# A change to a kernel

A Trainium2 kernel in raw Bass. Each change is traced through the code before it is run; then its result is given, and at the end why.

## The inputs

From the reference program:

~~~python
kernel_name = 'mk_decoder_preln_d1_seqx_r4_b651c7'
~~~

The reference program's inputs, by name, type and shape:

~~~text
x: float32 [8, 256, 256]
ctx_1024: float32 [8, 256, 256]
L0_attn_Wq: float32 [256, 256]
L0_attn_bq: float32 [256]
L0_attn_Wk: float32 [256, 256]
L0_attn_bk: float32 [256]
L0_attn_Wv: float32 [256, 256]
L0_attn_bv: float32 [256]
L0_attn_Wo: float32 [256, 256]
L0_attn_bo: float32 [256]
L0_xattn_wq_w: float32 [256, 256]
L0_xattn_wq_b: float32 [256]
L0_xattn_wk_w: float32 [256, 256]
L0_xattn_wk_b: float32 [256]
L0_xattn_wv_w: float32 [256, 256]
L0_xattn_wv_b: float32 [256]
L0_xattn_wc_w: float32 [256, 256]
L0_xattn_wc_b: float32 [256]
L0_ffn_Wr: float32 [256, 8]
L0_ffn_br: float32 [8]
L0_ffn_W1: float32 [8, 256, 1024]
L0_ffn_b1: float32 [8, 1024]
L0_ffn_W2: float32 [8, 1024, 256]
L0_ffn_b2: float32 [8, 256]
~~~

## The kernel

This version passes the check below. Parts that the changes do not touch are left out, as marked.

~~~python
from contextlib import ExitStack
import numpy as np
import concourse.bass as bass
from concourse import mybir
F32 = mybir.dt.float32
F16 = mybir.dt.float16
I32 = mybir.dt.int32
U32 = mybir.dt.uint32
ALU = mybir.AluOpType
ACT = mybir.ActivationFunctionType
AX = mybir.AxisListType
P = 128
BATCH, SEQ, D = 8, 256, 256
H, DH = 16, 16
KD = D // P
# ... lines 16 to 28 left out
SCALE = float(DH) ** -0.5
# ... lines 30 to 49 left out
    before = np.concatenate([e[None, :] < e[:, None], e[None, :] <= e[:, None]])
# ... lines 51 to 64 left out
def build(nc, x, ctxT, w_qkv, b_qkv, w_o, b_o, wx_q, wx_k, wx_v, wx_c, bx_q, bx_k, bx_v, bx_c,
          wr, br, w1, b1, w2, b2, cos, sin, cumsum_m, ident, rank_m, route_c, spare_x, spare_rows, rows, out):
    with ExitStack() as ctx:
# ... lines 68 to 70 left out
        def sem(name):
            return ctx.enter_context(nc.semaphore(name))
# ... lines 73 to 98 left out
        XC = 4 * P
        NC = TOKENS // XC
# ... lines 101 to 105 left out
        kv = sb("kv", [P, NC, KD, XC])
        weights_in = [*staged, *(kv[:, c].rearrange("p k s -> p (k s)") for c in range(2))]
# ... lines 108 to 138 left out
        k_relu = [early[:, NC + 2 + i] for i in range(2)]
# ... lines 140 to 178 left out
        bounds_of = sb("bounds_of", [P, 2 * E, E])
        bounds = sb("bounds", [P, 2 * E])
        place_of = sb("place_of", [P, NT, E])
        oh_place = sb("oh_place", [P, TOP, NT, E])
        place = sb("place", [P, TOP * NT])
        place_i = sb("place_i", [P, TOP * NT], I32)
        block_i = sb("block_i", [P, TOP * NT], I32)
        block_f = sb("block_f", [P, TOP * NT])
        pos = sb("pos", [P, TOP * NT])
        gate_parts = sb("gate_parts", [P, 2, TOP * NT], F16)
        table = sb("table", [P, TOP * NT, 3, NB], F16)
        reached = sb("reached", [P, NB + 1, E])
        owner = sb("owner", [P, NB + 1])
        spare_ids = sb("spare_ids", [P, NB])
        pos_oh = [X[:, i * 4 * P:(i + 1) * 4 * P].bitcast(F16).rearrange("p (j q) -> p j q", q=P) for i in range(TOP * NT // 8)]
        routing.close()
        scope = late
        hid = [sb(f"hid{i}", [P, KF, P]) for i in range(2)]
        hid_hi = [sb(f"hid_hi{i}", [P, KF, P], F16) for i in range(2)]
        hid_lo = [sb(f"hid_lo{i}", [P, KF, P], F16) for i in range(2)]
        gated_b2 = [sb(f"gated_b2{i}", [P, D]) for i in range(2)]
        y = [sb(f"y{i}", [P, D]) for i in range(2)]
        late.close()
        scope = ctx
        sb("before_w2", [P, (NC + 3) * KD * XC + 3 * TC * D + TC * (E + 2 * 8)])
        W2 = sb("W2", [P, E, KF, 2, D], F16)
        w1_now = [X[:, i * KD * DFF:(i + 1) * KD * DFF].bitcast(F16).rearrange("p (k h n) -> p k h n", k=KD, h=2) for i in range(2)]
        def const(name):
            at_, n = RC_AT[name]
            return route_sb[:, at_:at_ + n]
        s1_ps = ctx.enter_context(nc.psum_tensor("s1_ps", [P, 512], F32))
        s2_ps = [ctx.enter_context(nc.psum_tensor(f"s2_ps{i}", [P, 512], F32)) for i in range(2)]
        o_ps = ctx.enter_context(nc.psum_tensor("o_ps", [P, 512], F32))
        s_ps = [ctx.enter_context(nc.psum_tensor(f"s_ps{i}", [P, 4, SEQ], F32)) for i in range(2)]
        s_halves = [s_ps[i][:, 2 * j:2 * j + 2, :].rearrange("p h s -> p (h s)") for i in range(2) for j in range(2)]
        key_ps = [s_halves[0:2], s_halves[2:4]]
        x_ps = [s1_ps[:, :], s2_ps[0][:, :], s2_ps[1][:, :], *s_halves]
        rank_ps = s2_ps[0][:, 0:(NT + 1) * E].rearrange("p (t e) -> p t e", e=E)
        table_ps = s2_ps[1][:, 0:3 * NB]
        xgT_ps = [bank[:, 0:D].bitcast(F16).rearrange("p (h k s) -> p h k s", h=2, k=KD) for bank in (s1_ps, o_ps)]
        hid_ps = [s_ps[i][:, :, :].rearrange("p h s -> p (h s)").rearrange("p (m s) -> p m s", s=P) for i in range(2)]
        y_ps = [bank[:, 0:D] for bank in s2_ps]
        x0_loaded = sem("x0_loaded")
        x_loaded = sem("x_loaded")
        wqkv_loaded = sem("wqkv_loaded")
        wo_loaded = sem("wo_loaded")
        cross_loaded = sem("cross_loaded")
        stacks_cleared = sem("stacks_cleared")
        consts_set = sem("consts_set")
        half_set = sem("half_set")
        keys_cleared = sem("keys_cleared")
        id16_ready = sem("id16_ready")
        ln_stats = sem("ln_stats")
        ln_mv = sem("ln_mv")
        var_ready = sem("var_ready")
        guess_ready = sem("guess_ready")
        newton_step = sem("newton_step")
        ln_rstd = sem("ln_rstd")
        xn_ready = sem("xn_ready")
        s1_done = sem("s1_done")
        s1_moved = sem("s1_moved")
        v_ready = sem("v_ready")
        s2_done = sem("s2_done")
        s2_moved = [sem(f"s2_moved{i}") for i in range(2)]
        rot_c_ready = sem("rot_c_ready")
        rot_s_ready = sem("rot_s_ready")
        roped_ready = sem("roped_ready")
        hi_ready = sem("hi_ready")
        lo_ready = sem("lo_ready")
        even_kT_moved = sem("even_kT_moved")
        negm_ready = sem("negm_ready")
        xb_ready = sem("xb_ready")
        scores_ready = sem("scores_ready")
        exp_done = sem("exp_done")
        pv_done = sem("pv_done")
        o_scaled = sem("o_scaled")
        oT_ready = sem("oT_ready")
        rsums_ready = sem("rsums_ready")
        o_moved = sem("o_moved")
        wo_done = sem("wo_done")
# ... lines 259 to 264 stand in the diff
        x_done = sem("x_done")
        x_moved = [sem(f"x_moved{i}") for i in range(len(x_ps))]
        keys_loaded = sem("keys_loaded")
        ctx_loaded = [sem(f"ctx_loaded{i}") for i in range(NC)]
        xc_ready = sem("xc_ready")
        xc_normed = sem("xc_normed")
        x3_normed = sem("x3_normed")
        k_heads_ready = sem("k_heads_ready")
        ratio_ready = sem("ratio_ready")
        q_heads_ready = sem("q_heads_ready")
        mixed_ready = sem("mixed_ready")
        x3_high = sem("x3_high")
        x3_low = sem("x3_low")
        rows_stored = sem("rows_stored")
        x_stored = sem("x_stored")
        spare_stored = sem("spare_stored")
        best_found = sem("best_found")
        best_kept = sem("best_kept")
        route_loaded = sem("route_loaded")
        b2_loaded = sem("b2_loaded")
        gap_ready = sem("gap_ready")
        gap_exp = sem("gap_exp")
        choices_ready = sem("choices_ready")
        ranks_done = sem("ranks_done")
        routed = sem("routed")
        gates_split = sem("gates_split")
        table_ready = sem("table_ready")
        high_gates = sem("high_gates")
        pos_ready = sem("pos_ready")
        table_done = sem("table_done")
        experts_ready = sem("experts_ready")
        ids_ready = sem("ids_ready")
        ids_copied = sem("ids_copied")
        xg_transposed = [sem(f"xg_transposed{i}") for i in range(2)]
        first_xg_transposed = sem("first_xg_transposed")
        xgT_moved = sem("xgT_moved")
        first_done = sem("first_done")
        gelu_done = sem("gelu_done")
        hi_split = sem("hi_split")
        lo_split = sem("lo_split")
        second_done = sem("second_done")
        gated_b2_ready = sem("gated_b2_ready")
        y_ready = sem("y_ready")
        added = sem("added")
        w1_copied = sem("w1_copied")
        gathered = [sem(f"gathered{i}") for i in range(2)]
        w_loaded = [sem(f"w_loaded{i}") for i in range(4)]
        w_scaled = sem("w_scaled")
        w_high = sem("w_high")
        w_low = sem("w_low")
        second_low_dve = sem("second_low_dve")
        X_ORDER = [("xT", 0, 0, 0), ("xT", 0, 1, 0), ("q", 0, 0, 0), ("q", 0, 1, 0), ("xT", 1, 0, 0), ("xT", 1, 1, 0),
                   ("q", 1, 0, 0), ("q", 1, 1, 0), ("xT", 2, 0, 1), ("xT", 2, 1, 2), ("wc", 0, 0, 0), ("wc", 0, 1, 1),
                   ("q", 2, 0, 2), ("q", 2, 1, 0), ("wc", 1, 0, 1), ("wc", 1, 1, 2), ("x3T", 0, 0, 0), ("x3T", 0, 1, 1),
                   ("xT", 3, 0, 3), ("xT", 3, 1, 4), ("logits", 0, 0, 5), ("q", 3, 0, 6), ("q", 3, 1, 2), ("wc", 2, 0, 0),
                   ("wc", 2, 1, 1), ("xT", 4, 0, 3), ("xT", 4, 1, 4), ("q", 4, 0, 5), ("q", 4, 1, 6), ("x3T", 1, 0, 2),
                   ("x3T", 1, 1, 0), ("wc", 3, 0, 1), ("logits", 1, 0, 3), ("wc", 4, 0, 4), ("x3T", 2, 0, 5),
                   ("x3T", 2, 1, 6), ("logits", 2, 0, 2), ("x3T", 3, 0, 0), ("x3T", 3, 1, 1), ("logits", 3, 0, 3),
                   ("x3T", 4, 0, 4), ("x3T", 4, 1, 5), ("logits", 4, 0, 6)]
        def x_use(what, c, part=0):
            n = [u[:3] for u in X_ORDER].index((what, c, part))
            bank = X_ORDER[n][3]
            return n, bank, sum(u[3] == bank for u in X_ORDER[:n])
        def x_arrived(eng, what, c, part=0):
            n, bank, _ = x_use(what, c, part)
            eng.wait_ge(x_done, n + 1)
            return x_ps[bank], x_moved[bank]
        def x_left(eng, what, c, part=0):
            _, bank, before = x_use(what, c, part)
            eng.wait_ge(x_moved[bank], before + 1)
        LN_ORDER = [(2, 0), (2, 1), (2, 2), (2, 3), (3, 0), (3, 1), (2, 4), (3, 2), (3, 3), (3, 4)]
        def ln_use(which, c):
            n = LN_ORDER.index((which, c))
            base, before = n % LN_SETS * 4, sum(PIECES[p][1] for _, p in LN_ORDER[:n])
            return n, before, slice(base, base + PIECES[c][1])
        def tiles_to(c):
            return sum(PIECES[c])
        def beside(c):
            n = PIECES[c][1]
            return slice(n, 2 * n) if c == NP - 1 else slice(0, n)
# ... lines 345 to 360 left out
        def mixture(c, m):
            first, n = PIECES[c]
            return kv[:, first // TC, m, first % TC * P:(first % TC + n) * P]
# ... lines 364 to 522 left out
        def _(pool):
            nc.gpsimd.memset(minus_half[:, :], -0.5).then_inc(half_set, 1)
            pool.wait_ge(half_set, 1)
            def inverse_deviation(n, stats_done, of):
# ... lines 527 to 530 left out
                nc.gpsimd.tensor_scalar(var_eps[:, c], mv[:, of, 1], EPS, None, ALU.add).then_inc(var_ready, 1)
# ... lines 532 to 534 left out
                nc.gpsimd.tensor_tensor(newton[:, 0, c], guess[:, c], guess[:, c], ALU.mult).then_inc(newton_step, 1)
                pool.wait_ge(newton_step, 3 * n + 1)
                nc.gpsimd.tensor_tensor(newton[:, 1, c], newton[:, 0, c], var_eps[:, c], ALU.mult).then_inc(newton_step, 1)
                pool.wait_ge(half_set, 1)
                pool.wait_ge(newton_step, halved)
                nc.gpsimd.tensor_scalar(newton[:, 2, c], newton[:, 1, c], -0.5, 1.5, ALU.mult, ALU.add).then_inc(newton_step, 1)
                pool.wait_ge(newton_step, 3 * n + 3)
                nc.gpsimd.tensor_tensor(rstd[:, of], guess[:, c], newton[:, 2, c], ALU.mult).then_inc(ln_rstd, 1)
            def values(b, o):
# ... lines 544 to 547 left out
                nc.gpsimd.tensor_tensor(v1[o][:, :, :, 0:DH], v_raw[:, :, :].rearrange("p t (h d) -> p t h d", d=DH),
                                        bqkv_sb[:, 2 * D:].rearrange("p (h d) -> p h d", d=DH).unsqueeze(1)
                                        .to_broadcast([P, T, H, DH]), ALU.add).then_inc(v_ready, 1)
# ... lines 551 to 557 left out
            def add_output_bias(b):
# ... lines 559 to 561 left out
                nc.gpsimd.tensor_tensor(rows, rows, bo_sb[:, :].unsqueeze(1).to_broadcast([P, T, D]),
                                        ALU.add).then_inc(xb_ready, 1)
            def rotate(b, t):
                pool.wait_ge(s1_moved, S1_USES * b + U_QK[t] + 1)
                nc.gpsimd.tensor_tensor(
                    rot_c[:, t, :].rearrange("p (h d) -> p h d", d=DH),
                    qk[:, t, :].rearrange("p (h d) -> p h d", d=DH),
                    cos_sb[:, t, :].unsqueeze(1).to_broadcast([P, 2 * H, DH]), ALU.mult).then_inc(rot_c_ready, 1)
                pool.wait_ge(rot_c_ready, T * b + t + 1)
                pool.wait_ge(rot_s_ready, T * b + t + 1)
                nc.gpsimd.tensor_tensor(roped[:, t, :], rot_c[:, t, :], rot_s[:, t, :], ALU.add).then_inc(roped_ready, 1)
# ... lines 573 to 581 left out
            def shift(b, o, t):
# ... lines 583 to 587 left out
                nc.gpsimd.tensor_scalar(q_stack[o][:, t, :, ROW_MAX], mx[:, t, :], -1.0, None,
                                        ALU.mult).then_inc(negm_ready, 1)
            def ratios(c):
                for m in range(KD):
                    pool.wait_ge(cum_moved, KD * c + m + 1)
                    nc.gpsimd.tensor_tensor(kv[:, c, m, :], k_exp[c % 2][:, m, :], kv[:, c, m, :],
                                            ALU.mult).then_inc(ratio_ready, 1)
# ... lines 595 to 597 left out
            def add_cross_bias(c):
                pool.wait_ge(cross_loaded, CROSS_LOADS)
                pool.wait_ge(xc_normed, tiles_to(c))
                nc.gpsimd.tensor_tensor(chunk_rows(c), chunk_rows(c), bxc_sb[:, :].unsqueeze(1).to_broadcast([P, PIECES[c][1], D]),
                                        ALU.add).then_inc(xc_ready, 1)
            def mix(c):
                for m in range(KD):
                    pool.wait_ge(q_heads_ready, KD * c + m + 1)
                    nc.gpsimd.tensor_tensor(mixture(c, m), q_exp[:, m, tokens_beside(c)], mixture(c, m),
                                            ALU.mult).then_inc(mixed_ready, 1)
# ... lines 608 to 714 left out
            def gate_b2(i, o):
# ... lines 716 to 719 left out
                nc.gpsimd.tensor_tensor(gated_b2[o][:, :].unsqueeze(1), b2_sb[:, bass.ds(e, 1), :],
                                        block_gates[:, bass.ds(i, 1)].unsqueeze(2).to_broadcast([P, 1, D]),
                                        ALU.mult).then_inc(gated_b2_ready, 1)
            def add(i, o, copies):
                nc.gpsimd.tensor_copy(add_ids[o][:, :], block_rows[:, bass.ds(i, 1)]).then_inc(ids_copied, 1)
                copied, have, before = at(pool, copies + 1), at(pool, i + 1), at(pool, 16 * i)
                pool.wait_ge(half_set, 1)
                pool.wait_ge(ids_copied, copied)
                pool.wait_ge(y_ready, have)
                pool.wait_ge(added, before)
                nc.gpsimd.indirect_dma_start(out, bass.IndirectOffsetOnAxis(ap=add_ids[o][:, :], axis=0), y[o][:, :], None,
                                             compute_op=ALU.add).then_inc(added, 16)
            def block_step(two, o, ahead, e):
                i = 2 * two + o
                if ahead >= 3:
                    gather(i + 3, 1 - o, two + 1 + o, 3 + 2 * i)
                if isinstance(i, int) and i == 0:
                    pool.wait_ge(b2_loaded, 16)
                    pool.wait_ge(ids_ready, 3)
                gate_b2(i, o)
                add(i, o, 2 * i + 4 if ahead >= 3 else i + NB)
            for i in range(3):
                gather(i, i % 2, i // 2, i)
            blocks_in_turn(pool, block_step)
        @block.scalar
        def _(act):
            act.wait_ge(x0_loaded, 32)
            nc.scalar.copy(id16[:, :], id_sb[:, :]).then_inc(id16_ready, 1)
            def move_xnT(b):
                act.wait_ge(s1_done, S1_USES * b + U_XNT + 1)
                nc.scalar.copy(xnT[:, :, :], s1_ps[:, :].rearrange("p (k s) -> p k s", k=KD)).then_inc(s1_moved, 1)
            def move_v(b, t):
                act.wait_ge(s1_done, S1_USES * b + U_V[t] + 1)
                if t == 0 and (not isinstance(b, int) or b >= 1):
                    act.wait_ge(v_ready, b)
                nc.scalar.copy(v_raw[:, t, :], s1_ps[:, 0:D]).then_inc(s1_moved, 1)
            def high_parts(b, o, t):
                act.wait_ge(roped_ready, T * b + t + 1)
                heads = roped[:, t, :].rearrange("p (w h d) -> p w h d", w=2, d=DH)
                for w, dst in ((0, q_stack[o][:, t, :, 0:32].rearrange("p h (r d) -> p h r d", d=DH)),
                               (1, k_stack[:, t, :, :].rearrange("p h (r d) -> p h r d", d=DH)[:, :, 0:4:3, :])):
                    nc.scalar.copy(dst, heads[:, w].unsqueeze(2).to_broadcast([P, H, 2, DH])).then_inc(hi_ready, 1)
            def move_even_kT(b, o, r):
                bank, _ = s2_slot(b, U_KT[r])
                act.wait_ge(s2_done, S2_USES * b + U_KT[r] + 1)
                src = s2_ps[bank][:, :].bitcast(F16).rearrange("p (a s) -> p a s", s=SEQ)
                dst = kT[o][:, 8 * r:8 * r + 8, :].rearrange("p (a two) s -> p a two s", two=2)
                nc.scalar.copy(dst[0:64, :, 0, :], src[0:64]).then_inc(even_kT_moved, 1)
            def move_qmT(b, o, t):
                bank, _ = s2_slot(b, U_RT[t])
                act.wait_ge(s2_done, S2_USES * b + U_RT[t] + 1)
                src = s2_ps[bank][:, :].bitcast(F16).rearrange("p (a s) -> p a s", s=P)
                nc.scalar.copy(qmT[:, :, t * P:(t + 1) * P], src).then_inc(s2_moved[bank], 1)
            def exponentials(b, g):
                act.wait_ge(scores_ready, GROUPS * b + g + 1)
                if g >= 2:
                    act.wait_ge(pv_done, GROUPS * b + g - 1)
                nc.scalar.activation(probs[g % 2][:, :, :], s_ps[g % 2][:, :, :], ACT.Exp,
                                     scale=SCALE).then_inc(exp_done, 1)
            def first_layer(b, k):
                act.wait_ge(w_loaded[k], 16 * b + 16)
                nc.scalar.activation(staged[k][:, :], staged[k][:, :], ACT.Copy, scale=WSCALE).then_inc(w_scaled, 1)
                scaled = at(act, 2 * b + k + 1)
                act.wait_ge(consts_set, 3)
                act.wait_ge(w_scaled, scaled)
                nc.scalar.copy(W1[:, bass.ds(b, 1), k, 0, :], staged[k][:, :].unsqueeze(1)).then_inc(w_high, 1)
            def second_layer(u):
                place = second_place(u)
                high = second_half(W2[:, :, :, 0, :], u)
                act.wait_ge(w_loaded[place], 16 * second_loads(u))
                if u in DVE_HALVES:
                    nc.scalar.activation(high, loaded_half(u), ACT.Copy, scale=WSCALE).then_inc(w_high, 1)
                else:
                    nc.scalar.activation(loaded_half(u), loaded_half(u), ACT.Copy, scale=WSCALE).then_inc(w_scaled, 1)
                    act.wait_ge(w_scaled, 2 * E + pool_halves(u) + 1)
                    nc.scalar.copy(high, loaded_half(u)).then_inc(w_high, 1)
            def elu_parts(src, bias, exp, relu):
                nc.scalar.activation(exp, src, ACT.Exp, bias=bias)
                return nc.scalar.activation(relu, src, ACT.Relu, bias=bias)
            def key_parts(c):
                for m in range(KD):
                    act.wait_ge(k_done, KD * c + m + 1)
# ... lines 802 to 807 stand in the diff
                    if c == 0 and k == 0:
                        act.wait_ge(lo_ready, 3 * T * BATCH)
                    nc.scalar.copy(xT[:, k, tokens_beside(c)], src[:, 0:PIECES[c][1] * P]).then_inc(moved, 1)
            def query_parts(c):
                act.wait_ge(cross_loaded, CROSS_LOADS)
                for m in range(KD):
                    src, moved = x_arrived(act, "q", c, m)
                    if c > 0:
                        act.wait_ge(mixed_ready, KD * c)
                    elu_parts(src[:, 0:PIECES[c][1] * P], bxq_sb[:, m:m + 1], q_exp[:, m, tokens_beside(c)], q_relu[:, m, tokens_beside(c)]).then_inc(moved, 1)
            def move_x3T(c):
                for k in range(KD):
                    src, moved = x_arrived(act, "x3T", c, k)
                    if c > 0 and k == 0:
                        x_arrived(act, "logits", c - 1)
                    nc.scalar.copy(x3T[:, k, tokens_beside(c)], src[:, 0:PIECES[c][1] * P]).then_inc(moved, 1)
            def high_rows(c):
                act.wait_ge(x3_normed, tiles_to(c))
                if c == NC - 2:
                    act.wait_ge(q_heads_ready, KD * NP)
                elif c > 0:
                    act.wait_ge(rows_stored, 16 * min(c, NC - 2))
                nc.scalar.copy(row_parts(c)[:, :, 0:D], normalised(3, c)).then_inc(x3_high, 1)
            def step(j, o, stages, also):
                def probabilities(*groups):
                    for g in groups:
                        if stages[2]:
                            exponentials(j, g)
                        also(g + 1)
                also(0)
                if stages[0]:
                    move_xnT(j + 2)
                if stages[1]:
                    move_even_kT(j + 1, 1 - o, 1)
                probabilities(0, 1)
                if stages[0]:
                    first_layer(j + 2, 0)
                probabilities(2, 3, 4)
                if stages[0]:
                    high_parts(j + 2, o, 0)
                probabilities(5, 6, 7)
                if stages[0]:
                    high_parts(j + 2, o, 1)
                if stages[1]:
                    move_qmT(j + 1, 1 - o, 0)
                if stages[0]:
                    move_v(j + 2, 0)
                    move_v(j + 2, 1)
                also(9)
                if stages[0]:
                    first_layer(j + 2, 1)
                if stages[1]:
                    move_qmT(j + 1, 1 - o, 1)
                if stages[0]:
                    move_even_kT(j + 2, o, 0)
                also(10)
            def first_keys(n):
                if n == 1:
# ... lines 866 to 876 stand in the diff
                if n == 5:
                    query_parts(0)
                if n == 8:
                    move_xT(1)
                if n == 10:
                    query_parts(1)
            def last_mixing(n):
                if n == 2:
                    move_xT(2)
                if n == 4:
                    act.wait_ge(v_ready, BATCH)
                    second_layer(0)
                if n == 5:
                    second_layer(1)
                if n == 6:
                    query_parts(2)
                if n == 9:
                    move_x3T(0)
                if n == 10:
                    high_rows(0)
                    second_layer(2)
            act.wait_ge(consts_set, 3)
            iterations(act, step, (first_keys, last_keys), (first_mixing, last_mixing))
            act.wait_ge(o_moved, 1 + O_USES * BATCH)
            move_xT(3)
            query_parts(3)
            move_xT(4)
            second_layer(3)
            query_parts(4)
            move_x3T(1)
            high_rows(1)
            second_layer(4)
            move_x3T(2)
            high_rows(2)
            move_x3T(3)
            high_rows(3)
            move_x3T(4)
            high_rows(4)
            second_layer(5)
            act.wait_ge(gap_ready, 1)
            nc.scalar.activation(v_exp[:, :], v_gap[:, :], ACT.Exp).then_inc(gap_exp, 1)
            for u in range(6, 2 * E):
                second_layer(u)
            nc.scalar.activation(gelu_table[:, :], b1_sb[:, 0:1], ACT.Gelu_apprx_tanh)
            act.wait_ge(experts_ready, 2)
            def hidden(i, o):
                e = act.value_load(block_expert[0:1, bass.ds(i, 1)], min_val=0, max_val=E - 1)
                for m in range(KF):
                    have = at(act, 2 * i + m // (KF // 2) + 1)
                    split = at(act, 2 * i - 2)
                    act.wait_ge(consts_set, 3)
                    act.wait_ge(first_done, have)
                    if m == 0 and (not isinstance(i, int) or i >= 2):
                        act.wait_ge(lo_split, split)
                    nc.scalar.activation(hid[o][:, m, :], hid_ps[o][:, m, :], ACT.Gelu_apprx_tanh,
                                         bias=b1_sb[:, bass.ds(e * KF + m, 1)], scale=1 / WSCALE).then_inc(gelu_done, 1)
            def block_step(two, o, ahead, e):
                if ahead >= 1:
                    hidden(2 * two + o + 1, 1 - o)
            hidden(0, 0)
            blocks_in_turn(act, block_step)
        @block.vector
        def _(dve):
            def statistics(b):
                rows = seq_rows(b)
                if not isinstance(b, int) or b > 0:
                    dve.wait_ge(x_loaded, 16)
                for t in range(T):
                    nc.vector.bn_stats(stats[:, t, :], rows[:, t, :]).then_inc(ln_stats, 1)
                for t in range(T):
                    have = at(dve, T * b + t + 1)
                    dve.wait_ge(x0_loaded, 32)
                    dve.wait_ge(ln_stats, have)
                    nc.vector.bn_aggr(mv[:, t, :], stats[:, t, :]).then_inc(ln_mv, 1)
            def normalise(b):
                rows = seq_rows(b)
                dve.wait_ge(ln_rstd, b + 1)
                for t in range(T):
                    nc.vector.tensor_scalar(xn[:, t, :], rows[:, t, :], mv[:, t, 0:1], rstd[:, t:t + 1],
                                            ALU.subtract, ALU.mult).then_inc(xn_ready, 1)
            def add_bias(b, t):
                dve.wait_ge(s1_done, S1_USES * b + U_QK[t] + 1)
                nc.vector.tensor_tensor(qk[:, t, :], s1_ps[:, :], bqkv_sb[:, 0:2 * D], ALU.add).then_inc(s1_moved, 1)
            def rotate_swapped(b, t):
                dve.wait_ge(s1_moved, S1_USES * b + U_QK[t] + 1)
                src = qk[:, t, :].rearrange("p (h two e) -> p h two e", two=2, e=DH // 2)
                dst = rot_s[:, t, :].rearrange("p (h two e) -> p h two e", two=2, e=DH // 2)
                sn = sin_sb[:, t, :].rearrange("p (two e) -> p two e", two=2)
                for half in range(2):
                    last = nc.vector.tensor_tensor(
                        dst[:, :, half, :], src[:, :, 1 - half, :],
                        sn[:, half, :].unsqueeze(1).to_broadcast([P, 2 * H, DH // 2]), ALU.mult)
                last.then_inc(rot_s_ready, 1)
            def move_qT(b, r):
                bank, _ = s2_slot(b, U_QT[r])
                dve.wait_ge(s2_done, S2_USES * b + U_QT[r] + 1)
                src = s2_ps[bank][:, :].bitcast(F16).rearrange("p (a s) -> p a s", s=SEQ)
                nc.vector.tensor_copy(qT[:, 4 * r:4 * r + 4, :], src).then_inc(s2_moved[bank], 1)
            def move_odd_kT(b, o, r):
                bank, _ = s2_slot(b, U_KT[r])
                dve.wait_ge(s2_done, S2_USES * b + U_KT[r] + 1)
                src = s2_ps[bank][:, :].bitcast(F16).rearrange("p (a s) -> p a s", s=SEQ)
                dst = kT[o][:, 8 * r:8 * r + 8, :].rearrange("p (a two) s -> p a two s", two=2)
                nc.vector.tensor_copy(dst[64:128, :, 1, :], src[64:128]).then_inc(s2_moved[bank], 1)
            def maxima(b, first, count):
                for g in range(first, first + count):
                    t, pair = divmod(g, PAIRS)
                    bank, _ = s2_slot(b, U_SC[g])
                    dve.wait_ge(s2_done, S2_USES * b + U_SC[g] + 1)
                    nc.vector.reduce_max(mx[:, t, 2 * pair:2 * pair + 2],
                                         s2_ps[bank][:, :].rearrange("p (h s) -> p h s", h=2), AX.X).then_inc(s2_moved[bank], 1)
            def divide(b, half):
                dve.wait_ge(pv_done, GROUPS * b + 4 * half + 4)
                if half > 0:
                    dve.wait_ge(oT_ready, 2 * b + half)
                nc.vector.transpose(o_rows[:, :, :].rearrange("p c r -> p (c r)"), o_ps[:, :]).then_inc(o_moved, 1)
                dve.wait_ge(o_moved, 1 + O_USES * b + half + 1)
                nc.vector.reciprocal(rsums[:, :], o_rows[:, :, DH]).then_inc(rsums_ready, 1)
                dve.wait_ge(rsums_ready, 2 * b + half + 1)
                nc.vector.tensor_tensor(o_rows[:, :, 0:DH], o_rows[:, :, 0:DH],
                                        rsums[:, :].unsqueeze(2).to_broadcast([P, 2 * SEQ // 32, DH]),
                                        ALU.mult).then_inc(o_scaled, 1)
                dve.wait_ge(o_scaled, 2 * b + half + 1)
                nc.vector.transpose(oT[:, 2 * half:2 * half + 2, :].rearrange("p q s -> p (q s)"),
                                    o_rows[:, :, :].rearrange("p c r -> p (c r)")).then_inc(oT_ready, 1)
            def residual(b):
                dve.wait_ge(wo_done, b + 1)
                dve.wait_ge(xb_ready, b + 1)
                rows = seq_rows(b)
                nc.vector.tensor_tensor(rows, o_ps[:, :].rearrange("p (t d) -> p t d", t=T), rows,
                                        ALU.add).then_inc(o_moved, 1)
            def second_low(u):
                dve.wait_ge(w_high, 2 * E + u + 1)
                nc.vector.scalar_tensor_tensor(second_half(W2[:, :, :, 1, :], u), loaded_half(u), WSCALE,
                                               second_half(W2[:, :, :, 0, :], u), ALU.mult,
                                               ALU.subtract).then_inc(second_low_dve, 1)
            def key_heads(c):
                for m in range(KD):
                    dve.wait_ge(k_moved, KD * c + m + 1)
# ... lines 1016 to 1023 stand in the diff
                    dve.wait_ge(ratio_ready, KD * c + m + 1)
                    nc.vector.scalar_tensor_tensor(kv[:, c, m, :], key_ps[c % 2][m], bxv_sb[:, m:m + 1], kv[:, c, m, :],
                                                   ALU.add, ALU.mult).then_inc(v_moved, 1)
            def chunk_statistics(which, c):
                _, before, of = ln_use(which, c)
                if which == 3:
                    for half in halves(c):
                        x_left(dve, "wc", c, half)
                for t in range(PIECES[c][1]):
                    nc.vector.bn_stats(stats[:, t, :], chunk_rows(c)[:, t, :]).then_inc(ln_stats, 1)
                for t in range(PIECES[c][1]):
                    dve.wait_ge(ln_stats, XN0 + before + t + 1)
                    nc.vector.bn_aggr(mv[:, of.start + t, :], stats[:, t, :]).then_inc(ln_mv, 1)
            def normalise_chunk(which, c):
                n, _, of = ln_use(which, c)
                dst, normed = normalised(which, c), (xc_normed if which == 2 else x3_normed)
                if which == 2 and c == 0:
                    dve.wait_ge(s1_done, S1_USES * BATCH)
                elif which == 2:
                    x_arrived(dve, "xT", min(c, SHARERS) - 1, KD - 1)
                elif c == NC - 2:
                    x_arrived(dve, "xT", NP - 1, KD - 1)
                elif c > 0:
                    last = 0 if c == 1 else 1
                    x_arrived(dve, "x3T", last, KD - 1)
                    dve.wait_ge(x3_low, last + 1)
                dve.wait_ge(ln_rstd, LN0 + n + 1)
                for t in range(PIECES[c][1]):
                    i = of.start + t
                    nc.vector.tensor_scalar(dst[:, t, :], chunk_rows(c)[:, t, :], mv[:, i, 0:1], rstd[:, i:i + 1],
                                            ALU.subtract, ALU.mult).then_inc(normed, 1)
            def query_heads(c):
                for m in range(KD):
                    x_left(dve, "q", c, m)
                    nc.vector.scalar_tensor_tensor(q_exp[:, m, tokens_beside(c)], q_exp[:, m, tokens_beside(c)], 1.0, q_relu[:, m, tokens_beside(c)],
                                                   ALU.min, ALU.add).then_inc(q_heads_ready, 1)
            def cross_residual(c):
                dve.wait_ge(xc_ready, c + 1)
                for half in halves(c):
                    src, moved = x_arrived(dve, "wc", c, half)
                    part = chunk_rows(c)[:, 2 * half:2 * half + 2, :]
                    nc.vector.tensor_tensor(part, src.rearrange("p (t d) -> p t d", t=2), part, ALU.add).then_inc(moved, 1)
            def choose(c):
                src, moved = x_arrived(dve, "logits", c)
                first, n = PIECES[c]
                nc.vector.tensor_tensor(lg[:, 0:n, :], src[:, 0:n * E].rearrange("p (t e) -> p t e", e=E),
                                        br_sb[:, :].unsqueeze(1).to_broadcast([P, n, E]), ALU.add).then_inc(moved, 1)
                x_left(dve, "logits", c)
                for t in range(n):
                    nc.vector.max(best_v[:, t, :], lg[:, t, :]).then_inc(best_found, 1)
                for t in range(n):
                    dve.wait_ge(best_found, 2 * first + t + 1)
                    nc.vector.max_index(best_e[:, t, :], best_v[:, t, :], lg[:, t, :]).then_inc(best_found, 1)
                dve.wait_ge(best_found, 2 * first + 2 * n)
                tiles = slice(first, first + n)
                nc.vector.tensor_copy(top_v[:, :, tiles], best_v[:, 0:n, 0:TOP].rearrange("p t k -> p k t")).then_inc(best_kept, 1)
                nc.vector.tensor_copy(top_e[:, :, tiles], best_e[:, 0:n, 0:TOP].rearrange("p t k -> p k t")).then_inc(best_kept, 1)
            def step(j, o, stages, also):
                def s2_max(first, count):
                    if stages[1]:
                        maxima(j + 1, first, count)
                also(0)
                if stages[1]:
                    move_odd_kT(j + 1, 1 - o, 1)
                s2_max(0, 2)
                also(1)
                if stages[0]:
                    add_bias(j + 2, 0)
                s2_max(2, 2)
                also(2)
                if stages[0]:
                    rotate_swapped(j + 2, 0)
                s2_max(4, 3)
                also(3)
                if stages[2]:
                    divide(j, 0)
                also(4)
                s2_max(7, 1)
                if stages[0]:
                    add_bias(j + 2, 1)
# ... lines 1104 to 1231 left out
            nc.vector.tensor_tensor(oh_any[:, 0:NT, :], oh[:, 0], oh[:, 1], ALU.add).then_inc(choices_ready, 1)
            dve.wait_ge(gap_exp, 1)
            nc.vector.tensor_scalar(v_sum[:, :], v_exp[:, :], 1.0, None, ALU.add).then_inc(routed, 1)
            dve.wait_ge(routed, 2)
            nc.vector.reciprocal(gates[:, 0, :], v_sum[:, :]).then_inc(routed, 1)
            dve.wait_ge(routed, 3)
            nc.vector.tensor_tensor(gates[:, 1, :], v_exp[:, :], gates[:, 0, :], ALU.mult).then_inc(routed, 1)
            all_gates = gates[:, :, :].rearrange("p k t -> p (k t)")
            dve.wait_ge(routed, 4)
            nc.vector.tensor_scalar(gate_parts[:, 0, :], all_gates, GSCALE, None, ALU.mult).then_inc(gates_split, 1)
            dve.wait_ge(gates_split, 1)
            nc.vector.scalar_tensor_tensor(gate_parts[:, 1, :], all_gates, GSCALE, gate_parts[:, 0, :],
                                           ALU.mult, ALU.subtract).then_inc(gates_split, 1)
# ... lines 1245 to 1251 left out
            nc.vector.tensor_tensor(bounds_of[:, :, :], const("before").rearrange("p (w e) -> p w e", e=E),
                                    expert_blocks[:, :].unsqueeze(1).to_broadcast([P, 2 * E, E]), ALU.mult).then_inc(routed, 1)
# ... lines 1254 to 1256 left out
            nc.vector.scalar_tensor_tensor(place_of[:, :, :], bounds[:, 0:E].unsqueeze(1).to_broadcast([P, NT, E]), float(P),
                                           rank_ps[:, 0:NT, :], ALU.mult, ALU.add).then_inc(routed, 1)
            dve.wait_ge(routed, 9)
            nc.vector.tensor_tensor(oh_place[:, :, :, :], oh[:, :, :, :], place_of[:, :, :].unsqueeze(1).to_broadcast(by_choice),
                                    ALU.mult).then_inc(routed, 1)
# ... lines 1262 to 1271 left out
            nc.vector.scalar_tensor_tensor(pos[:, :], block_f[:, :], float(-P), place[:, :], ALU.mult, ALU.add).then_inc(routed, 1)
# ... lines 1273 to 1282 left out
            for w in range(2):
                nc.vector.tensor_tensor(table[:, :, 1 + w, :], table[:, :, 0, :],
                                        gate_parts[:, w, :].unsqueeze(2).to_broadcast(by_block), ALU.mult).then_inc(table_ready, 1)
            dve.wait_ge(table_ready, 2)
            for k in range(TOP):
                tiles = table[:, k * NT:(k + 1) * NT, 0, :]
                nc.vector.tensor_tensor(tiles, tiles, const("tokens").unsqueeze(2).to_broadcast([P, NT, NB]),
                                        ALU.mult).then_inc(table_ready, 1)
# ... lines 1291 to 1303 left out
            nc.vector.scalar_tensor_tensor(expert_pairs[:, :], two_by_two[:, :, 1], float(E), two_by_two[:, :, 0],
                                           ALU.mult, ALU.add).then_inc(experts_ready, 1)
            dve.wait_ge(table_done, 1)
            nc.vector.tensor_scalar(spare_ids[:, :], table_ps[:, 0:NB], 0.0, const("spare_row"), ALU.is_ge,
                                    ALU.mult).then_inc(routed, 1)
            dve.wait_ge(routed, 20)
            nc.vector.scalar_tensor_tensor(block_rows[:, :], table_ps[:, 0:NB], float(TOKENS), spare_ids[:, :],
                                           ALU.add, ALU.add).then_inc(ids_ready, 1)
            nc.vector.tensor_scalar(block_gates[:, :], table_ps[:, NB:2 * NB], 1 / GSCALE, None, ALU.mult).then_inc(high_gates, 1)
            dve.wait_ge(high_gates, 1)
            nc.vector.scalar_tensor_tensor(block_gates[:, :], table_ps[:, 2 * NB:], 1 / GSCALE, block_gates[:, :],
                                           ALU.mult, ALU.add).then_inc(ids_ready, 1)
            dve.wait_ge(ids_ready, 2)
            nc.vector.tensor_scalar(block_scales[:, :], block_gates[:, :], 1 / WSCALE, None, ALU.mult).then_inc(ids_ready, 1)
# ... lines 1318 to 1337 left out
            def gated_output(i, o):
# ... lines 1339 to 1344 left out
                nc.vector.scalar_tensor_tensor(y[o][:, :], y_ps[o], block_scales[:, bass.ds(i, 1)], gated_b2[o][:, :],
                                               ALU.mult, ALU.add).then_inc(y_ready, 1)
# ... lines 1347 to 1367 left out
        def _(pe):
# ... lines 1369 to 1462 left out
            def project_keys(c):
                pe.wait_ge(keys_loaded, KEYS_LOADS)
                pe.wait_ge(ctx_loaded[c], 16)
                for m in range(KD):
                    if c >= 2:
                        pe.wait_ge(v_moved, KD * (c - 2) + m + 1)
                    project_features(key_ps[c % 2][m], m, wxkv_sb[:, 0], ctx_sb[c]).then_inc(k_done, 1)
            def sum_keys(c):
                for m in range(KD):
                    pe.wait_ge(k_heads_ready, KD * c + m + 1)
                    for k in range(m + 1):
                        last = nc.tensor.matmul(key_ps[c % 2][m], cum_sb[:, k, m * P:(m + 1) * P], k_exp[c % 2][:, k, :],
                                                start=(k == 0), stop=(k == m))
                    last.then_inc(cum_done, 1)
            def project_values(c):
                for m in range(KD):
                    pe.wait_ge(cum_moved, KD * c + m + 1)
                    project_features(key_ps[c % 2][m], m, wxkv_sb[:, 1], ctx_sb[c]).then_inc(v_done, 1)
# ... lines 1481 to 1755 left out
~~~

## The check

Each version is built for the chip and then run in the instruction-level simulator with its race detector on. The run must end, and the outputs must be finite and agree with the reference within bounds. A version can fail by a data race, a semaphore race, a deadlock, NaN or inf, wrong values, a read of memory that it has not written, or a refusal by the build. The simulator fills memory that was never written with NaN and refuses most reads of bytes that still belong to an earlier tile.

## Change 1, to the kernel above

~~~diff
--- before.py
+++ after.py
@@ -259,6 +259,8 @@
         k_done = sem("k_done")
         k_moved = sem("k_moved")
         cum_done = sem("cum_done")
+        sums_guessed = sem("sums_guessed")
+        sums_tried = sem("sums_tried")
         cum_moved = sem("cum_moved")
         v_done = sem("v_done")
         v_moved = sem("v_moved")
@@ -802,6 +804,11 @@
                     if c >= 2:
                         act.wait_ge(ratio_ready, KD * (c - 1))
                     elu_parts(key_ps[c % 2][m], bxk_sb[:, m:m + 1], k_exp[c % 2][:, m, :], k_relu[c % 2][:, m, :]).then_inc(k_moved, 1)
+            def guess_inverses(c):
+                for m in range(KD):
+                    act.wait_ge(cum_done, KD * c + m + 1)
+                    nc.scalar.activation(kv[:, c, m, :], key_ps[c % 2][m], ACT.Ln)
+                    nc.scalar.activation(kv[:, c, m, :], kv[:, c, m, :], ACT.Exp, scale=-1.0).then_inc(sums_guessed, 1)
             def move_xT(c):
                 for k in range(KD):
                     src, moved = x_arrived(act, "xT", c, k)
@@ -866,11 +873,19 @@
                     key_parts(0)
                 if n == 5:
                     key_parts(1)
+                if n == 7:
+                    guess_inverses(0)
+                if n == 8:
+                    guess_inverses(1)
                 if n == 10:
                     key_parts(2)
             def last_keys(n):
+                if n == 3:
+                    guess_inverses(2)
                 if n == 5:
                     key_parts(3)
+                if n == 6:
+                    guess_inverses(3)
             def first_mixing(n):
                 if n == 3:
                     move_xT(0)
@@ -1016,8 +1031,12 @@
                     nc.vector.scalar_tensor_tensor(k_exp[c % 2][:, m, :], k_exp[c % 2][:, m, :], 1.0, k_relu[c % 2][:, m, :],
                                                    ALU.min, ALU.add).then_inc(k_heads_ready, 1)
             def inverse_sums(c, m):
-                dve.wait_ge(cum_done, KD * c + m + 1)
-                nc.vector.reciprocal(kv[:, c, m, :], key_ps[c % 2][m]).then_inc(cum_moved, 1)
+                n = KD * c + m + 1
+                tried = k_relu[c % 2][:, m, :]
+                dve.wait_ge(sums_guessed, n)
+                nc.vector.scalar_tensor_tensor(tried, key_ps[c % 2][m], -1.0, kv[:, c, m, :], ALU.mult, ALU.mult).then_inc(sums_tried, 1)
+                dve.wait_ge(sums_tried, n)
+                nc.vector.scalar_tensor_tensor(kv[:, c, m, :], tried, 2.0, kv[:, c, m, :], ALU.add, ALU.mult).then_inc(cum_moved, 1)
             def weighted_values(c):
                 for m in range(KD):
                     dve.wait_ge(v_done, KD * c + m + 1)
~~~

### Trace

1. Hunks in order.
 - Semaphores: two new ones, `sums_guessed` and `sums_tried`.
 - ACT: new `guess_inverses(c)`. Per m it waits on `cum_done`, writes `kv[:, c, m, :]` with Ln of `key_ps[c % 2][m]`, then rewrites the same bytes with Exp, scale -1, and increments `sums_guessed`.
 - ACT schedule: calls at n == 7 (chunk 0) and n == 8 (chunk 1) in `first_keys`, at n == 3 (chunk 2) and n == 6 (chunk 3) in `last_keys`.
 - DVE: `inverse_sums(c, m)` loses the reciprocal and its direct `cum_done` wait. It gains a trial into `k_relu[c % 2][:, m, :]` with `sums_tried`, and a second op into `kv` with `cum_moved`.

2. Counts. KD = 256/128 = 2, NC = 2048/512 = 4. `sums_guessed` rises once per (c, m), from 1 to 8. For c=0, m=0 the DVE waits for 1; for c=1, m=1 it waits for 4; for c=3, m=1 it waits for 8. ACT calls chunks 0, 1, 2, 3 in that order, so value n means the n-th pair. `sums_tried` follows the same numbering, and `cum_moved` still gets one increment per pair. Counts agree.

3. Arithmetic. With S in the bank and g = exp(-ln S), `tried` = (S * -1) * g = -Sg. The second op gives (-Sg + 2) * g = g(2 - Sg), one Newton step towards 1/S. The sums are of ELU-plus-one style values, min(exp,1) + relu, so they are positive for ordinary inputs and Ln is defined. The ScalarE error for exp is a few hundred ULP at most, and the Newton step squares a small relative error. Values are fine if each op sees its input.

4. Operand legality. Ln reads PSUM and writes SBUF on ScalarE, which is allowed. The first DVE op has one PSUM and one SBUF input; the second has two SBUF inputs from partition 0. All are [128, 512], one bank. Nothing here is illegal.

5. PSUM use. Can PE overwrite `key_ps[c % 2][m]` while ACT or DVE still reads it? `project_values(c)` waits `cum_moved >= KD*c+m+1`, which comes from the second DVE op, after the first read the bank and after `sums_guessed` from ACT. ACT Ln finishes before Exp's increment. DVE reads the bank only after that increment, so ACT and DVE do not share the bank for one m; for m=1 ACT is in the other bank. Closed by `pe.wait_ge(cum_moved, ...)` and `dve.wait_ge(sums_guessed, n)`.

6. `k_relu` reuse as `tried`. Who else touches these bytes? `key_heads(c)` reads them on DVE and increments `k_heads_ready`. PE waits on that before `sum_keys`, whose `cum_done` ACT waits on before the guess. So the read is done before the overwrite. For chunks 0 and 1 the next writer is ACT `key_parts(c+2)`, which waits `ratio_ready >= KD*(c+1)`; for c=0 that is 2, both pool ratios of chunk 0, each after `cum_moved`. That closes the write-after-read for these chunks as well.

7. DVE neighbours inside `inverse_sums`. The second op reads `tried` just written by the first, and `dve.wait_ge(sums_tried, n)` stands between. For c=0, m=0 it waits for 1, which is that op's own increment. This same-engine read-after-write is ordered.

8. ACT neighbours inside `guess_inverses`. The lines are `nc.scalar.activation(kv[:, c, m, :], key_ps[c % 2][m], ACT.Ln)` and then `nc.scalar.activation(kv[:, c, m, :], kv[:, c, m, :], ACT.Exp, scale=-1.0).then_inc(sums_guessed, 1)`. Does anything make Exp wait for Ln's writes? The Ln carries no increment, and no `act.wait_ge` stands between the two. The only wait, `cum_done`, is ahead of Ln. For c=0, m=0 the stream is wait cum_done>=1, Ln, Exp, +1; for c=3, m=1 it is wait cum_done>=8, Ln, Exp, +1. Each trip has the same gap.

9. Does queue order on ScalarE supply that order? The Trainium skill's VectorE page, on its DRAIN, states that a same-engine read-after-write is not safe without a semaphore. It measured stale reads on DVE and also for a ScalarE accumulator output used as the next op's scale. Its ScalarE page adds that back-to-back ACTIVATEs overlap by about 93 ns. The full tile here is a different operand form from that accumulator case, but overlap means Exp may start reading before Ln's last writes land. The write of Exp over Ln's output is likewise unordered by any semaphore.

10. Comparison with neighbouring ACT code, to see if a wait is implied. `first_layer` scales `staged[k]` in place, increments `w_scaled`, waits `act.wait_ge(w_scaled, scaled)` and only then copies from it. `second_layer` does likewise in its else branch. `elu_parts` has two unsynchronised activations, but both read `src` and write different tiles, so no dependence exists there. The Ln/Exp pair is a true dependence with no such line. The suspicion stands on all 8 trips.

11. Deadlock. ACT blocks at n == 7 until `cum_done` reaches 2, which needs PE `sum_keys(0)` and DVE `key_heads(0)`. The DVE and PE call positions are in omitted lines, so their interleaving cannot be checked in full. ACT has already issued `key_parts(0)` and `key_parts(1)` by then, and `key_parts(2)` at n == 10 comes after both guesses, so no printed line shows a cycle.

12. `kv` as staging for weights. `weights_in` uses `kv[:, 0]` and `kv[:, 1]`. ACT now writes there after `cum_done` where DVE wrote before, under the same threshold. Some later readers of the weights staging are in omitted lines; the first printed gate is the same.

13. Weighing. Counts, PSUM handover, scratch reuse and arithmetic hold. A deadlock is possible only through unseen call positions. The Ln to Exp in-place pair is unordered on every schedule, and is met at the first `guess_inverses(0)` trip. The forecast is that the race detector reports the read and write of `kv[:, 0, 0, :]` on the Scalar engine.

Verdict before the run: it fails with a data race (chance of passing: 4 in 100).

### Result

The version failed with a data race.

~~~text
RaceCondition: Single-core race (core 0)
READ(kv) without proper synchronization with prior op WRITE(kv) which is Activation instruction #15, but this READ is only synchronized with Activation instructions through #7.
Prior Instruction I-1181 : ACT Activation wait:S[cum_done]>=1 out=[dt.float32@kv_set:[[4096, 128], [1, 512]]] in=[dt.float32@s_ps0_set:[[1024, 128], [1, 512]], 0, 1, 0] func=ActivationFunctionType.Ln 
Current Instruction I-1182 : ACT Activation out=[dt.float32@kv_set:[[4096, 128], [1, 512]]] in=[dt.float32@kv_set:[[4096, 128], [1, 512]], 0, -1, 0] func=ActivationFunctionType.Exp  update:S[sums_guessed]++1
~~~

## Trying a fix

Step 8 found this fault. The prior WRITE(kv) is Ln, I-1181, waiting on `cum_done` >= 1; the unsynchronised READ(kv) is Exp, I-1182, which only increments `sums_guessed`. Exp's read is covered through Activation #7, not #15. Ln needs its own completion count, awaited before Exp.

~~~diff
--- before.py
+++ after.py
@@ -260,4 +260,5 @@
         k_moved = sem("k_moved")
         cum_done = sem("cum_done")
+        sums_logged = sem("sums_logged")
         sums_guessed = sem("sums_guessed")
         sums_tried = sem("sums_tried")
@@ -808,5 +809,6 @@
                 for m in range(KD):
                     act.wait_ge(cum_done, KD * c + m + 1)
-                    nc.scalar.activation(kv[:, c, m, :], key_ps[c % 2][m], ACT.Ln)
+                    nc.scalar.activation(kv[:, c, m, :], key_ps[c % 2][m], ACT.Ln).then_inc(sums_logged, 1)
+                    act.wait_ge(sums_logged, KD * c + m + 1)
                     nc.scalar.activation(kv[:, c, m, :], kv[:, c, m, :], ACT.Exp, scale=-1.0).then_inc(sums_guessed, 1)
             def move_xT(c):
~~~

`sums_logged` rises once per pair, 1 to 8, and each wait equals the count its own Ln reaches, so Exp's read and write both follow Ln's write and the wait always ends. The cost is one more semaphore and one wait per pair. What remains is what the first stop may have hidden: a cycle through the left-out DVE and PE call positions, or a reuse of `k_relu` ordered only by older events. The printed waits show neither, so a pass is likely. Chance of passing: 80 in 100.

The patched version passed the check.

The run confirms that the count on Ln and the wait before its Exp remove the race, and that no other fault shows in the simulator; the patched version was not run on a chip. The patch cures the fault and keeps the change whole. It gives up any overlap of an Ln with its own Exp, and each chunk's second Ln is issued only after the first Ln has completed. No printed line shows another place to mend.

## Why change 1 failed

The deciding rule, as the race detector applies it, is that queue order on ScalarE or VectorE does not order a read after a write; a completion increment and a wait, or an explicit drain, must. Before the change one reciprocal read the bank and wrote `kv`, so no value passed through `kv` inside the step.

A chip is likely exposed too (not run). For a full tile on ScalarE that is an inference from the stale reads and the overlap that step 9 takes from the Trainium skill.

The trace in hindsight. The forecast of the trace was right. Step 8 decided it, and step 10 showed the guarded pattern in `first_layer`. Recounted: KD = 2, NC = 4, eight pairs, thresholds 1 to 8. Step 11 rested on left-out call positions of DVE and PE, and step 12 on left-out readers of the staging. The patched version keeps those call positions and ends its run, which settles the deadlock doubt for the check; no race was reported on the staging either. For the simulator's inputs the run also bears out the arithmetic of step 3 and the `k_relu` reuse of step 6, since the repair leaves both as they were.

To carry over. When a ScalarE or VectorE instruction reads what an earlier instruction wrote, on the same engine too, check that a wait ahead of the read covers the completion of that write. A change that splits one instruction into two with a value passed between them creates such a pair.
